# A change to a kernel

A Trainium2 kernel in raw Bass. Each change is traced through the code before it is run; then its result is given, and at the end why.

## The inputs

From the reference program:

~~~python
kernel_name = 'mk_seq_postln_d1_jaxref_r4_e3fa3f'
~~~

The reference program's inputs, by name, type and shape:

~~~text
L0_attn_x: float32 [4, 1024, 256]
L0_attn_w_wave: float32 [256, 24]
L0_attn_b_wave: float32 [24]
L0_attn_w_query: float32 [256, 128]
L0_attn_b_query: float32 [128]
L0_attn_key_weight: float32 [16]
L0_attn_w_se1: float32 [256, 64]
L0_attn_b_se1: float32 [64]
L0_attn_w_se2: float32 [64, 256]
L0_attn_b_se2: float32 [256]
L0_attn_w_out: float32 [256, 256]
L0_ffn_ln1_w: float32 [256]
L0_ffn_ln1_b: float32 [256]
L0_ffn_w_qkv: float32 [256, 768]
L0_ffn_w_proj: float32 [256, 256]
L0_ffn_ln2_w: float32 [256]
L0_ffn_ln2_b: float32 [256]
L0_ffn_gate_w: float32 [256, 8]
L0_ffn_gate_b: float32 [8]
L0_ffn_w1: float32 [8, 256, 1024]
L0_ffn_w2: float32 [8, 1024, 256]
~~~

## The kernel

This version passes the check below. Parts that the changes do not touch are left out, as marked.

~~~python
import concourse.bass as bass
from concourse import mybir
from contextlib import ExitStack
F32 = mybir.dt.float32
BF16 = mybir.dt.bfloat16
I32 = mybir.dt.int32
U16 = mybir.dt.uint16
ALU = mybir.AluOpType
ACT = mybir.ActivationFunctionType
AX = mybir.AxisListType
P = 128
B, L, C = 4, 1024, 256
TOKENS = B * L
# ... lines 14 to 22 left out
H, DK = 16, 16
E, HID = 8, 1024
# ... lines 25 to 35 left out
    def wait(self, n=None):
# ... lines 37 to 40 left out
def build(nc, io, dr):
    with ExitStack() as top:
# ... lines 43 to 56 left out
        opening = Opening(sem, lambda *a: sb(top, *a))
        with ExitStack() as wave:
# ... lines 59 to 66 left out
            wave_sampling(nc, sem, sb, ps, io, dr, ident, identb, par, weights, grid, gates, gate_loads, gates_in, opening)
# ... lines 68 to 73 left out
        yn, y_out = [sb(top, f"at_yn{i}", [P, 8, 2, 2 * DK]) for i in range(2)], [sem(f"at_y_out{i}") for i in range(2)]
        with ExitStack() as both:
            att = attention_buffers(sem, lambda *a: sb(both, *a))
            with ExitStack() as ctx:
                gate_and_project(nc, sem, lambda *a: sb(ctx, *a), lambda *a: ps(ctx, *a), io, dr, ident, gates, gates_in, opening, att)
# ... lines 79 to 81 left out
        expert, at = sb(top, "expert", [MT, 1], I32), sb(top, "tile_row", [MT, 1], I32)
        row, row_in = [sb(top, f"ex_row{i}", [P, ROW]) for i in range(8)], [sem(f"ex_row_in{i}") for i in range(8)]
        w1, w1_in = [sb(top, f"ex_w1{i}", [P, KC, HID]) for i in range(3)], [sem(f"ex_w1_in{i}") for i in range(3)]
        with ExitStack() as ctx:
            project_and_route(nc, sem, lambda *a: sb(ctx, *a), lambda *a: ps(ctx, *a), io, dr, ident, projs, projs_in, expert, at, first_in, first_loaded,
                              [(s, 32 * (B * H // 2 // 4)) for s in y_out], row, row_in, w1, w1_in, opening.residuals)
# ... lines 88 to 236 left out
def wave_sampling(nc, sem, sb, ps, io, dr, ident, identb, par, A, grid, gates, later, later_in, opening):
# ... lines 238 to 258 left out
    RING = 3
# ... lines 260 to 268 left out
    with ExitStack() as ctx:
        AT = [sb(ctx, f"ws_AT{q}", [P, HEADS, P]) for q in range(2)]
        KB = [opening.steps, sb(ctx, "ws_steps", [P, WTOT], BF16)]
        HB = sb(ctx, "ws_hit", [P, WTOT], BF16)
        HT = [opening.hits, sb(ctx, "ws_hitT", [P, NS + G, P], BF16)]
# ... lines 274 to 277 left out
        xb = [opening.x, sb(ctx, "ws_x", [P, BT, C])]
        xe = [opening.xe, sb(ctx, "ws_xe", [P, BT, WH, WD])]
# ... lines 280 to 284 left out
        squeezed, excited = pA[0][:, 0:opening.HALF], pA[1][:].rearrange("p (h k n) -> p h k n", h=2, k=KC)
# ... lines 286 to 290 left out
        ot_out = opening.out_stored
# ... lines 292 to 328 left out
        with nc.Block() as block, nc.allow_non_contiguous_dma(reason="per-channel vectors"):
            @block.sync
            def _(sp):
# ... lines 332 to 343 left out
                def open_gate():
# ... lines 345 to 347 left out
                    for i in range(2):
                        sp.dma_start(opening.oT[:, i, :, :], dr["outT"].rearrange("(k p) n -> p k n", p=P)[:, :, i * (G * P):(i + 1) * (G * P)]).then_inc(opening.o_in[i], 16)
                    sp.wait_ge(ready, READY0 + (2 * B - 1) * (WH * G))
                    sp.dma_start(opening.xc, io["L0_attn_x"].rearrange("b l c -> (b l) c")[0:G * P, :].rearrange("(t p) c -> p t c", p=P)).then_inc(opening.x_in, 16)
# ... lines 352 to 396 left out
            def _(a):
# ... lines 398 to 423 left out
                def unit(n, g, first, last):
                    for h in range(WH):
                        exps(n, g, h)
                        if h == 1 and not first:
                            drain(n - 1, 0)
                        if h == 5 and not first:
# ... lines 430 to 471 left out
                a.wait_ge(opening.se1, 1)
                nc.scalar.activation(opening.s1, squeezed, ACT.Silu, bias=gates[4][:, 0:1]).then_inc(opening.silu1, 1)
                a.wait_ge(opening.half, 1)
                a.wait_ge(opening.se2, opening.EXCITES)
                for k in range(KC):
                    nc.scalar.activation(opening.th[:, k, :].rearrange("p (h n) -> p h n", h=2), excited[:, :, k, :], ACT.Tanh,
                                         bias=opening.hb2[:, k:k + 1], scale=0.5).then_inc(opening.tanhed, 1)
                drain(2 * B - 1, 1)
            @block.vector
            def _(dve):
# ... lines 482 to 526 left out
                def unit(n, g, first, last):
# ... lines 528 to 610 left out
                v.tensor_scalar(opening.hb2[:], gates[5][:], 0.5, None, ALU.mult).then_inc(opening.half, 1)
                dve.wait_ge(opening.tanhed, KC)
                dve.wait_ge(opening.o_in[0], 16)
                v.scalar_tensor_tensor(out=opening.gated, in0=opening.th, scalar=1.0, in1=opening.oT[:, 0, :, :],
                                       op0=ALU.add, op1=ALU.mult).then_inc(opening.gate, 1)
            @block.tensor
            def _(pe):
# ... lines 618 to 672 left out
                def unit(n, g, first, last):
                    for q in range(UCH):
                        turn(n, g, q // NCH - 1 if q >= NCH else None, q % NCH)
                        if q in AT1 and not first:
# ... lines 677 to 708 left out
                pe.wait_ge(opening.o_in[0], 16)
                pe.wait_ge(free, 2 * B * UCH + 1)
                for k in range(KC):
                    for h in range(2):
                        last = nc.tensor.matmul(squeezed[h * SE:(h + 1) * SE, :], gates[0][:, k, :],
                                                opening.oT[:, 0, k, h * opening.HALF:(h + 1) * opening.HALF], start=(k == 0), stop=(k == KC - 1))
                last.then_inc(opening.se1, 1)
                for i in range(2):
                    products(2 * B - 1, 1, 1, i)
                pe.wait_ge(opening.silu1, 1)
                pe.wait_ge(free, 2 * B * UCH + 2)
                for k in range(KC):
                    for h in range(2):
                        nc.tensor.matmul(excited[:, h, k, :], gates[1][h * SE:(h + 1) * SE, k, :], opening.s1[h * SE:(h + 1) * SE, :],
                                         start=True, stop=True).then_inc(opening.se2, 1)
                for i in range(2, NJ):
                    products(2 * B - 1, 1, 1, i)
class Opening:
    T = 4
    N = T * P
    HALF = N // 2
    EXCITES = 2 * KC
    def __init__(self, sem, sb):
# ... lines 732 to 740 left out
        self.se1, self.silu1, self.se2, self.tanhed, self.gate = (sem("gp_" + n) for n in ("se1", "silu1", "se2", "tanh", "gated"))
        self.out_stored = [sem(f"ws_ot_out{i}") for i in range(2)]
class Scores:
    STACK = [(0, 0), (0, 1), (1, 0), (1, 1), (0, 2), (2, 0)]
    ROWS = DK * len(STACK)
    FULL = ROWS + 3
    RING = 4
# ... lines 748 to 753 left out
    LOADS = 2 * len(STACK) * 16
def attention_buffers(sem, sb):
    a = Scores()
    a.qst = [sb(f"at_q{i}", [a.FULL, 2, L], BF16) for i in range(a.RING)]
    a.kst = [sb(f"at_k{i}", [a.FULL, 2, L], BF16) for i in range(a.RING)]
    a.vst = [sb(f"at_v{i}", [P, BT, 2, 2 * DK]) for i in range(a.RING)]
# ... lines 760 to 765 left out
    a.one_rows, a.red, a.mxmm, a.topped, a.topT, a.split, a.rows_in = (sem("at_" + n) for n in (
        "ones", "reduced", "maxima", "top", "topT", "top_split", "top_rows"))
# ... lines 768 to 783 left out
def gate_and_project(nc, sem, sb, ps, io, dr, ident, weights, w_in, opening, att):
    T, N, HALF, EXCITES = opening.T, opening.N, opening.HALF, opening.EXCITES
    CHUNKS = TOKENS // N
    PARTS = 6
    wse1, wse2, wout, wqkv, bse1, bse2, ln_w, ln_b = weights
    hb2, oT, xc, s1, th, gated = opening.hb2, opening.oT, opening.xc, opening.s1, opening.th, opening.gated
# ... lines 790 to 792 left out
    seen, warm = sb("gp_seen", [P, 1]), sb("gp_warm", [P, 1])
# ... lines 794 to 797 left out
    vb = sb("gp_v", [P, T, H, 2 * DK])
# ... lines 799 to 803 left out
    FIRST = CHUNKS - att.MAXIMA // 8
    pQ = [ps(f"gp_pQ{i}", [P, N]) for i in range(3)]
    o_in, x_in = opening.o_in, opening.x_in
    se1, silu1, se2, tanhed, gate = opening.se1, opening.silu1, opening.se2, opening.tanhed, opening.gate
    ones, outed, silu3 = (sem("gp_" + n) for n in ("consts", "wout", "silu3"))
# ... lines 809 to 818 left out
    def ahead(eng, chunk):
        chunk(0, None, True)
        chunk(1, 0, True)
        for i in range(2, CHUNKS - 1):
            chunk(i, i - 1, True)
        chunk(CHUNKS - 1, CHUNKS - 2, False)
    with nc.Block() as block, nc.allow_non_contiguous_dma(reason="per-channel vectors"):
        @block.sync
        def _(sp):
            def load_sums(i):
                sp.wait_ge(se1, i)
                for stored in opening.out_stored:
                    sp.wait_ge(stored, 16 * (i + 1))
# ... lines 832 to 840 left out
            def store_v(c):
                sp.wait_ge(vd, c * 2 + 2)
                sp.dma_start(tokens(dr["v"], c), vb[:].rearrange("p t h d -> p t (h d)")).then_inc(v_out, 16)
            def load_scores(u):
# ... lines 845 to 848 left out
                def part(d, n):
                    return d[n, u * (2 * DK):(u + 1) * (2 * DK), 0:L].rearrange("(h d) n -> d h n", d=DK)
                for n, (pq, pk) in enumerate(att.STACK):
                    rows = slice(n * DK, (n + 1) * DK)
                    sp.dma_start(att.qst[u][rows, :, :], part(dr["qs"], pq)).then_inc(att.ld[u], 16)
                    sp.dma_start(att.kst[u][rows, :, :], part(dr["ks"], pk)).then_inc(att.ld[u], 16)
                sp.dma_start(att.vst[u][:].rearrange("p t h d -> p t (h d)"),
                             dr["v"][0:L, u * (4 * DK):(u + 1) * (4 * DK)].rearrange("(t p) n -> p t n", p=P)).then_inc(att.v_in[u], 16)
            def chunk(i, prev):
                if i + 1 < CHUNKS:
# ... lines 859 to 864 left out
                if i + 2 < CHUNKS:
# ... lines 866 to 873 left out
            for i in range(2, CHUNKS):
                chunk(i, i - 1)
            sp.wait_ge(att.split, att.TOPS)
            for n in range(3):
                sp.dma_start(att.qst[0][att.ROWS + n:att.ROWS + n + 1, :, :].rearrange("o h (t n) -> o (h t) n", t=BT),
                             att.top3[0][:, n, :]).then_inc(att.rows_in, 16)
            for q in range(4):
                store_split(CHUNKS - 1, q)
            store_v(CHUNKS - 1)
        @block.scalar
        def _(a):
# ... lines 885 to 889 left out
            def gate_out(i):
                if i:
                    a.wait_ge(gate, i)
# ... lines 893 to 904 left out
            def top(c, q):
                a.wait_ge(part, c * PARTS + q + 1)
                a.wait_ge(s_out[q], c * 16)
                a.activation(split[q][:, 0, :], pQ[q % 3][:], ACT.Copy, scale=DK ** -0.5 if q < 2 else 1.0).then_inc(hi, 1)
                a.wait_ge(left, c * 4 + q + 1)
                a.activation(split[q][:, 1, :], rest[q][:], ACT.Copy).then_inc(midd, 1)
            def values(c, q):
                a.wait_ge(part, c * PARTS + q + 1)
                a.wait_ge(v_out, c * 16)
                if c == 0:
                    a.wait_ge(ones, 3)
                a.copy(vb[:, 2 * (q - 4):2 * (q - 4) + 2, :, 0:DK],
# ... lines 917 to 934 left out
            for q in range(4):
                top(CHUNKS - 1, q)
            for q in range(4, 6):
                values(CHUNKS - 1, q)
            nc.scalar.activation(warm[:], hb2[:, 0:1], ACT.Exp)
        @block.vector
        def _(dve):
            v = nc.vector
            def remain(c, q):
# ... lines 944 to 946 left out
                v.scalar_tensor_tensor(out=rest[q][:], in0=pQ[q % 3][:], scalar=DK ** -0.5 if q < 2 else 1.0,
# ... lines 948 to 951 left out
            def gate_sums(i):
                dve.wait_ge(tanhed, i * KC + KC)
                if i:
                    dve.wait_ge(outed, i)
                v.scalar_tensor_tensor(out=gated, in0=th, scalar=1.0,
                                       in1=oT[:, bass.ds(i % 2, 1), :, :].rearrange("p o k n -> p (o k) n"), op0=ALU.add,
                                       op1=ALU.mult).then_inc(gate, 1)
            def peak(n):
                w, m = n // att.MAXIMA, n % att.MAXIMA
                dve.wait_ge(att.mxmm, n + 1)
                v.reduce_max(att.mx[w][:, m // 2, m % 2:m % 2 + 1], LATE[n % 3] if w else pM[:], AX.X).then_inc(att.red, 1)
            def peaks(i, first, last):
                if i >= FIRST:
                    for n in range(first, last):
                        peak((i - FIRST) * 8 + n)
            def split_tops():
                t = att.top3[0]
                dve.wait_ge(att.topT, 1)
                v.tensor_scalar(t[:, 0, :], negT, -1.0, None, ALU.mult).then_inc(att.split, 1)
                dve.wait_ge(att.split, 1)
                v.scalar_tensor_tensor(out=att.tail[:], in0=negT, scalar=-1.0, in1=t[:, 0, :], op0=ALU.mult, op1=ALU.subtract).then_inc(att.split, 1)
                dve.wait_ge(att.split, 2)
                v.tensor_copy(t[:, 1, :], att.tail[:]).then_inc(att.split, 1)
                dve.wait_ge(att.split, 3)
                v.tensor_tensor(t[:, 2, :], att.tail[:], t[:, 1, :], ALU.subtract).then_inc(att.split, 1)
            def chunk(i, prev, more):
                peaks(i, 0, 2)
                dve.wait_ge(silu3, i + 1)
                dve.wait_ge(x_in, i * 16 + 16)
                v.tensor_tensor(res[:], so[:], xc, ALU.add).then_inc(added, 1)
                dve.wait_ge(added, i + 1)
                for t in range(T):
                    v.bn_stats(st[:, t, :], res[:, t, :]).then_inc(stats, 1)
                dve.wait_ge(stats, i * T + T)
                v.tensor_copy(seen[:], st[:, T - 1, 0:1]).then_inc(waited, 1)
                for t in range(T):
                    v.bn_aggr(mv[:, t, :], st[:, t, :]).then_inc(aggred, 1)
                peaks(i, 2, 3)
                if prev is not None:
                    remain(prev, 0)
                peaks(i, 3, 4)
                if prev is not None:
                    remain(prev, 1)
                dve.wait_ge(inv, i * INV + 2)
                if i:
                    dve.wait_ge(y_out, i * 16)
                for t in range(T):
                    v.tensor_scalar(y0[:, t, :], res[:, t, :], mv[:, t, 0:1], rs[:, t:t + 1],
                                    ALU.subtract, ALU.mult).then_inc(y0d, 1)
                peaks(i, 4, 5)
                dve.wait_ge(inv, i * INV + INV)
                for t in range(T):
                    dve.wait_ge(y0d, i * T + t + 1)
                    v.tensor_scalar(n1[:, t, :], y0[:, t, :], rs2[:, t:t + 1], None, ALU.mult).then_inc(n1d, 1)
                if prev is not None:
                    low(prev, 0)
                    low(prev, 1)
                    remain(prev, 2)
                peaks(i, 5, 6)
                if more:
                    gate_sums(i + 1)
                peaks(i, 6, 7)
                if prev is not None:
                    remain(prev, 3)
                    low(prev, 2)
                    low(prev, 3)
                peaks(i, 7, 8)
            ahead(dve, chunk)
            dve.wait_ge(att.red, att.MAXIMA)
            v.tensor_tensor(att.top_[:], att.mx[0][:, :, 0], att.mx[0][:, :, 1], ALU.max).then_inc(att.topped, 1)
            split_tops()
            peak(att.MAXIMA)
            peak(att.MAXIMA + 1)
            for q in range(4):
                remain(CHUNKS - 1, q)
                if q:
                    low(CHUNKS - 1, q - 1)
                peak(att.MAXIMA + 2 + q)
            low(CHUNKS - 1, 3)
            for n in range(6, att.EARLY):
                peak(att.MAXIMA + n)
        @block.gpsimd
        def _(pool):
# ... lines 1035 to 1044 stand in the diff
                pool.wait_ge(n1d, i * T)
                c.link(g.tensor_tensor(ve[:], mv[:, :, 1], eps[:], ALU.add))
                c.link(g.tensor_tensor(rs[:], ve[:], power[:], ALU.pow))
                c.link(g.tensor_tensor(vn[:], mv[:, :, 1], rs[:], ALU.mult))
# ... lines 1049 to 1058 stand in the diff
        def _(pe):
            pe.wait_ge(w_in, WAITS)
            def parts(c, q):
                pe.wait_ge(zd, c * KC + KC)
                if q < 3:
                    pe.wait_ge(vd, c * 2)
                    pe.wait_ge(left, c * 4)
                else:
                    pe.wait_ge(left, c * 4 + q - 2)
                if q < 4:
                    for k in range(KC):
                        last = nc.tensor.matmul(pQ[q % 3][:], wqkv[:, k, q * P:(q + 1) * P], zT[:, k, :],
                                                start=(k == 0), stop=(k == KC - 1))
                else:
                    for t in range(2):
                        for k in range(KC):
                            tile = 2 * (q - 4) + t
                            last = nc.tensor.matmul(pQ[q % 3][:, t * C:(t + 1) * C], zT[:, k, tile * P:(tile + 1) * P],
                                                    wqkv[:, k, 2 * C:3 * C], start=(k == 0), stop=(k == KC - 1))
                last.then_inc(part, 1)
            def squeeze(i):
                pe.wait_ge(o_in[i % 2], i // 2 * 16 + 16)
                if i:
                    pe.wait_ge(silu1, i)
                if i >= 2:
                    pe.wait_ge(zd, (i - 1) * KC)
                for k in range(KC):
                    for h in range(2):
                        last = nc.tensor.matmul(pA[h * SE:(h + 1) * SE, 0, 0:HALF], wse1[:, k, :],
                                                oT[:, bass.ds(i % 2, 1), k, h * HALF:(h + 1) * HALF], start=(k == 0), stop=(k == KC - 1))
                last.then_inc(se1, 1)
            def excite(i):
                pe.wait_ge(silu1, i + 1)
                if i:
                    pe.wait_ge(silu3, i)
                for k in range(KC):
                    for h in range(2):
                        nc.tensor.matmul(pE[:, h, k, :], wse2[h * SE:(h + 1) * SE, k, :],
                                         s1[h * SE:(h + 1) * SE, :], start=True, stop=True).then_inc(se2, 1)
            def peak(n):
                w, m = n // att.MAXIMA, n % att.MAXIMA
                h, nt, kh = m // (2 * BT), m // 2 % BT, m % 2
                if m == 0:
                    pe.wait_ge(att.ld[w], att.LOADS)
                if w:
                    pe.wait_ge(silu3, CHUNKS)
                    if n % 3 == 0:
                        pe.wait_ge(att.split, 2)
                    if m >= 3:
                        pe.wait_ge(att.red, n - 2)
                elif n:
                    pe.wait_ge(att.red, n)
                nc.tensor.matmul(LATE[n % 3] if w else pM[:], att.qst[w][0:att.ROWS, h, nt * P:(nt + 1) * P],
                                 att.kst[w][0:att.ROWS, h, kh * N:(kh + 1) * N], start=True, stop=True).then_inc(att.mxmm, 1)
            def peaks(i, n):
                if i >= FIRST:
                    peak((i - FIRST) * 8 + n)
            def chunk(i, prev, more):
                pe.wait_ge(gate, i + 1)
                if prev is not None:
                    pe.wait_ge(silu3, i)
                for t in range(T):
                    if t == T // 2:
                        peaks(i, 0)
                    for k in range(KC):
                        last = nc.tensor.matmul(pO[:, t, :], gated[:, k, t * P:(t + 1) * P], wout[:, k, :],
                                                start=(k == 0), stop=(k == KC - 1))
                last.then_inc(outed, 1)
                peaks(i, 1)
                if prev is not None:
                    parts(prev, 0)
                peaks(i, 2)
                if more:
                    squeeze(i + 1)
                if prev is not None:
                    parts(prev, 1)
                    peaks(i, 3)
                    parts(prev, 2)
                peaks(i, 4)
                if more:
# ... lines 1139 to 1156 left out
            for q in range(PARTS):
                parts(CHUNKS - 1, q)
# ... lines 1159 to 1161 left out
def attention(nc, sem, sb, ps, io, dr, ident, w2, w_in, later, later_in, first_in, first_loaded, yn, y_out, att):
    UNITS = B * H // 2
    STACK, ROWS, FULL, RING, LOADS = att.STACK, att.ROWS, att.FULL, att.RING, att.LOADS
    PIECES, MAXIMA, TOPS, TURN, PER = att.PIECES, att.MAXIMA, att.TOPS, att.TURN, att.PER
    HALF = L // 2
    CHUNKS = TOKENS // HALF
# ... lines 1168 to 1170 left out
    qst, kst, vst, mx, top_, tail, top3 = att.qst, att.kst, att.vst, att.mx, att.top_, att.tail, att.top3
    ld, v_in, one_rows, red, mxmm = att.ld, att.v_in, att.one_rows, att.red, att.mxmm
# ... lines 1173 to 1178 left out
    pacc, pm = ps("at_pacc", [P, HALF]), ps("at_pm", [P, 8, 2, 2 * DK])
# ... lines 1180 to 1182 left out
    with nc.Block() as block, nc.allow_non_contiguous_dma(reason="per-channel vectors"):
# ... lines 1184 to 1205 left out
        def _(sp):
# ... lines 1207 to 1209 left out
            def load(i, u):
                b, pair = place(i, u)
                def part(d, n):
                    return d[n, bass.ds(pair * (2 * DK), 2 * DK), bass.ds(b * L, L)].rearrange("(h d) n -> d h n", d=DK)
                for n, (pq, pk) in enumerate(STACK):
                    rows = slice(n * DK, (n + 1) * DK)
                    sp.dma_start(qst[u][rows, :, :], part(dr["qs"], pq)).then_inc(ld[u], 16)
                    sp.dma_start(kst[u][rows, :, :], part(dr["ks"], pk)).then_inc(ld[u], 16)
                sp.dma_start(vst[u][:].rearrange("p t h d -> p t (h d)"),
                             dr["v"][bass.ds(b * L, L), bass.ds(pair * (4 * DK), 4 * DK)].rearrange("(t p) n -> p t n", p=P)).then_inc(v_in[u], 16)
            def store_top(w, u):
                sp.wait_ge(split, w * TOPS + TOPS)
                for n in range(3):
                    sp.dma_start(qst[u][ROWS + n:ROWS + n + 1, :, :].rearrange("o h (t n) -> o (h t) n", t=BT),
                                 top3[u % 2][:, n, :]).then_inc(rows_in, 16)
            def store_y(w, i, u):
                b, pair = place(i, u - 1)
                sp.wait_ge(yd, w + 1)
                y = dr["Y"][bass.ds(b * L, L), bass.ds(pair * (2 * DK), 4 * DK)].rearrange("(x t p) c -> x p t c", x=2, p=P)
# ... lines 1229 to 1231 left out
            def unit(w, i, u):
                first, left = isinstance(w, int) and w == 0, not isinstance(w, int) or w + 3 < UNITS
                if left and not first:
# ... lines 1235 to 1240 left out
                elif not first:
# ... lines 1242 to 1248 left out
            for done in [att.y0_out, att.v_out] + att.split_out:
                sp.wait_ge(done, 16 * CHUNKS)
# ... lines 1251 to 1279 left out
        def _(dve):
# ... lines 1281 to 1302 left out
            def invert(w):
                dve.wait_ge(oT, w + 1)
                v.reciprocal(rden[:], pm[:, :, :, DK]).then_inc(rd, 1)
            def normalise(w, i, u):
# ... lines 1307 to 1309 left out
                v.tensor_tensor(yn[u // 2][:, :, u % 2, :].rearrange("p t (h d) -> p t h d", h=2), pm[:, :, :, 0:DK],
                                rden[:].unsqueeze(3).to_broadcast([P, 8, 2, DK]), ALU.mult).then_inc(yd, 1)
            def unit(w, i, u):
                first = isinstance(w, int) and w == 0
                for s in range(BT):
                    ms = beside(w, u, s)
                    for n in range(PER):
                        if ms:
                            maximum(*ms[n])
                        if s == 2 and not first:
# ... lines 1320 to 1333 left out
        def _(pe):
            def maximum(w, u, m):
# ... lines 1336 to 1340 left out
                nc.tensor.matmul(pmx[bank(m)][:], qst[u][0:ROWS, h, nt * P:(nt + 1) * P],
                                 kst[u][0:ROWS, h, kh * HALF:(kh + 1) * HALF], start=True, stop=True).then_inc(mxmm, 1)
# ... lines 1343 to 1351 left out
            def scores(w, u, k):
# ... lines 1353 to 1355 left out
                nc.tensor.matmul(pst[bank(k)][:], kst[u][:, h, t * P:(t + 1) * P],
                                 qst[u][:, h, p * HALF:(p + 1) * HALF], start=True, stop=True).then_inc(scored, 1)
            def values(w, u, s):
# ... lines 1359 to 1361 left out
                for p in range(2):
                    for h in range(2):
                        at = (2 * p + h) * 2 * DK
                        last = nc.tensor.matmul(pacc[at:at + 2 * DK, :], vst[u][:, s, h, :],
                                                pt[(2 * s + p) % 4][:, h, :], start=(s == 0), stop=(s == BT - 1))
                last.then_inc(pv, 1)
            def unit(w, i, u):
                first = isinstance(w, int) and w == 0
                pe.wait_ge(rows_in, (w + 1) * 48)
                pe.wait_ge(v_in[u], (i + 1) * 16)
                for s in range(BT):
                    ms = beside(w, u, s)
                    k, n = 4 * s, 0
                    for what in ORDER:
# ... lines 1376 to 1382 left out
                        elif what == "V":
                            if s:
                                values(w, u, s - 1)
                            elif not first:
                                values(w - 1, (u - 1) % RING, BT - 1)
                            if s == 2 and not first:
# ... lines 1389 to 1391 left out
                            if s == TURN and turns(w):
                                if not first:
# ... lines 1394 to 1396 left out
            pe.wait_ge(one_rows, RING)
# ... lines 1398 to 1410 left out
def project_and_route(nc, sem, sb, ps, io, dr, ident, weights, w_in, expert, at, first_in, first_loaded, y_out, first_rows, rows_in, w1, w1_in, x2):
    SIZES = [4] * (TILES // 4 - 1) + [2, 2]
    FIRST = [sum(SIZES[:i]) for i in range(len(SIZES) + 1)]
    CHUNKS = len(SIZES)
    T = max(SIZES)
    N = T * P
# ... lines 1417 to 1421 left out
    RING = 4
    rows = [sb(f"pg_rows{i}", [P, T, ROW]) for i in range(RING)]
    logits = sb("pg_logits", [P, T, E])
    top1, eq, m8, first = sb("pg_max", [P, T]), sb("pg_eq", [P, T, E]), sb("pg_m8", [P, T, E]), sb("pg_first", [P, T])
    hot, lower, ones = sb("pg_hot", [P, T, E], BF16), sb("pg_lower", [P, P], BF16), sb("pg_ones", [P, P], BF16)
# ... lines 1427 to 1431 left out
    below, earlier = sb("pg_below", [MT, E, E]), sb("pg_earlier", [MT, E, E])
    begun, hops, gaps = (sb("pg_" + n, [MT, E]) for n in ("begun", "hops", "gaps"))
    js, js128, exf, atf, lastf = (sb("pg_" + n, [MT, 1]) for n in ("js", "js128", "exf", "atf", "lastf"))
    st, mv, seen = sb("pg_st", [P, T, 6]), sb("pg_mv", [P, T, 2]), sb("pg_seen", [P, 1])
# ... lines 1436 to 1445 left out
    turned, yTd, outed, added, stats, waited, aggred, rooted, inv, n2d, nT, zd, gated = (sem("pg_" + n) for n in (
        "turned", "yT", "projected", "added", "stats", "waited", "aggr", "root", "rstd", "n2", "n2T", "zT", "gate"))
# ... lines 1448 to 1453 left out
    def rounds():
        for i in range(CHUNKS + 2):
            yield (i if i < CHUNKS else None), (i - 1 if 0 < i <= CHUNKS else None), (i - 2 if i >= 2 else None)
    with nc.Block() as block, nc.allow_non_contiguous_dma(reason="per-channel vectors"):
        @block.sync
        def _(sp):
            for i in range(1, CHUNKS):
# ... lines 1461 to 1476 left out
            for i in range(CHUNKS - RING, CHUNKS):
# ... lines 1478 to 1481 left out
        def _(pool):
# ... lines 1483 to 1487 left out
            g.memset(ones[:], 1.0).then_inc(consts, 1)
# ... lines 1489 to 1494 left out
            g.affine_select(out=lower[:], in_=ones[:], compare_op=ALU.is_gt, fill=0.0, base=0,
# ... lines 1496 to 1522 left out
            for i in range(CHUNKS):
                send(i)
                if i and i - 1 + RING < CHUNKS:
                    number(i - 1 + RING)
        @block.scalar
        def _(a):
# ... lines 1529 to 1556 left out
            for i, prev, pp in rounds():
                if i is not None and i + 1 < CHUNKS:
# ... lines 1559 to 1565 left out
        def _(dve):
# ... lines 1567 to 1572 left out
            def route_chunk(i):
# ... lines 1574 to 1581 left out
                c.link(v.tensor_reduce(first[:, 0:n], m8[:, 0:n, :], AX.X, ALU.max))
                v.tensor_tensor(hot[:, 0:n, :], each_token(first, n), each_expert(back, n), ALU.is_equal).then_inc(hotd, 1)
# ... lines 1584 to 1639 left out
            dve.wait_ge(placed, CHUNKS)
# ... lines 1641 to 1661 left out
        def _(pe):
# ... lines 1663 to 1688 left out
            def count(i):
# ... lines 1690 to 1694 left out
                for t in range(n):
                    for b in range(t):
                        nc.tensor.matmul(pC[:, t, :], ones[:], hot[:, b, :], start=(b == 0), stop=False)
                    nc.tensor.matmul(pC[:, t, :], lower[:], hot[:, t, :], start=(t == 0), stop=True)
                for t in range(n):
                    last = nc.tensor.matmul(pC[:, T, :], ones[:], hot[:, t, :], start=(t == 0), stop=(t == n - 1))
                last.then_inc(counted, 1)
            def gate(i):
# ... lines 1703 to 1711 left out
            for i, prev, pp in rounds():
                if i is not None:
                    project(i)
                if pp is not None:
                    gate(pp)
                if i is not None and i + 1 < CHUNKS:
# ... lines 1718 to 1722 left out
def experts(nc, sem, sb, ps, io, dr, ident, w2, weights, expert, at, row, row_in, w1, w1_in):
    HC = HID // P
    ln_w, ln_b = weights[3:5]
    ROWS, WBUFS, OUTS = len(row), len(w1), 4
    xo = [sb(f"ex_out{i}", [P, C]) for i in range(OUTS)]
    x, st, mv, seen = sb("ex_x", [P, C]), sb("ex_st", [P, 6]), sb("ex_mv", [P, 2]), sb("ex_seen", [P, 1])
# ... lines 1729 to 1737 left out
    with nc.Block() as block:
        @block.sync
        def _(sp):
            def load_row(j):
                r = sp.value_load(at[j:j + 1, :], min_val=0, max_val=E * REGION - P)
                if j >= ROWS:
                    n = j - ROWS
                    sp.wait_ge(sent[n % 2], n // 2 * 16 + 16)
                sp.dma_start(row[j % ROWS][:], dr["routed"][bass.ds(r, P), :]).then_inc(row_in[j % ROWS], 16)
# ... lines 1747 to 1761 left out
        def _(pool):
# ... lines 1763 to 1766 left out
            for j in range(MT):
# ... lines 1768 to 1776 left out
                pool.indirect_dma_start(out=out, out_offset=bass.IndirectOffsetOnAxis(ap=row[j % ROWS][:, 2 * C:2 * C + 1].bitcast(I32), axis=0),
# ... lines 1778 to 1800 left out
        def _(dve):
            v = nc.vector
            def turn(j):
                dve.wait_ge(row_in[j % ROWS], j // ROWS * 16 + 16)
                if j >= 3:
                    dve.wait_ge(zd, (j - 1) * KC)
                z = row[j % ROWS][:, 0:C].rearrange("p (k c) -> p k c", k=KC)
# ... lines 1808 to 1814 left out
            for j in range(MT):
# ... lines 1816 to 1818 left out
                v.tensor_tensor(x[:], pY[:], row[j % ROWS][:, C:2 * C], ALU.add).then_inc(added, 1)
# ... lines 1820 to 1862 left out
SCRATCH = {
# ... lines 1864 to 1867 left out
    "v": ([TOKENS, H * 2 * DK], F32),
# ... lines 1869 to 1890 left out
~~~

## The check

Each version is built for the chip and then run in the instruction-level simulator with its race detector on. The run must end, and the outputs must be finite and agree with the reference within bounds. A version can fail by a data race, a semaphore race, a deadlock, NaN or inf, wrong values, a read of memory that it has not written, or a refusal by the build. The simulator fills memory that was never written with NaN and refuses most reads of bytes that still belong to an earlier tile. The race detector takes semaphore waits and drains, with what follows from them, as order. Queue order serves between TensorE's matmuls and transposes, except in the row-tile case below; on another engine it does not order a compute instruction's write after an earlier compute instruction's read, whatever the distance. It also counts as data races, when nothing orders them, two engines on one PSUM bank and 32-partition quadrant, reads included; two matmuls from different row tiles of one tiling mode into one bank and quadrant; and two Pool instructions in which different Q7 cores both read or both write the same 16 partitions, the cores being counted from each operand's start partition. A wait on an engine's compute instruction covers its earlier compute instructions. Most reads of SBUF or PSUM bytes last written under another tensor's name are refused, padding included.

## Change 1, to the kernel above

~~~diff
--- before.py
+++ after.py
@@ -1035,10 +1035,12 @@
             g = nc.gpsimd
             g.memset(eps[:], EPS).then_inc(ones, 1)
             g.memset(power[:], -0.5).then_inc(ones, 1)
-            for stored in opening.out_stored:
-                pool.wait_ge(stored, 16 * CHUNKS)
-            g.memset(vb[:, :, :, DK:2 * DK], 1.0).then_inc(ones, 1)
-            pool.wait_ge(ones, 3)
+            pool.wait_ge(ones, 2)
+            def one_rows(first):
+                last = first + att.RING // 2
+                for k in att.kst[first:last]:
+                    g.memset(k[att.ROWS:att.FULL, :, :], 1.0).then_inc(att.one_rows, 1)
+                pool.wait_ge(att.one_rows, last)
             def chunk(i):
                 c = Chain(pool, inv, i * INV)
                 pool.wait_ge(aggred, i * T + T)
@@ -1049,10 +1051,14 @@
                 c.link(g.tensor_tensor(ve[:], vn[:], rs[:], ALU.mult))
                 c.link(g.tensor_tensor(vn[:], ve[:], eps[:], ALU.add))
                 c.link(g.tensor_tensor(rs2[:], vn[:], power[:], ALU.pow))
+            one_rows(0)
             chunk(0)
-            for k in att.kst:
-                g.memset(k[att.ROWS:att.FULL, :, :], 1.0).then_inc(att.one_rows, 1)
-            pool.wait_ge(att.one_rows, att.RING)
+            for stored in opening.out_stored:
+                pool.wait_ge(stored, 16 * CHUNKS)
+            pool.wait_ge(gate, 2)
+            g.memset(vb[:, :, :, DK:2 * DK], 1.0).then_inc(ones, 1)
+            pool.wait_ge(ones, 3)
+            one_rows(att.RING // 2)
             for i in range(1, CHUNKS):
                 chunk(i)
         @block.tensor
~~~

### Trace

1. Hunks in order.
   - Hunk 1 removes the `out_stored` waits, the `vb` ones memset and `wait_ge(ones, 3)` from before `chunk(0)`. It adds `wait_ge(ones, 2)` and a helper `one_rows(first)`, which memsets rows 96..98 of `att.kst[first:last]`.
   - Hunk 2 calls `one_rows(0)` before `chunk(0)`. After it come the `out_stored` waits, a new `wait_ge(gate, 2)`, the `vb` memset, `wait_ge(ones, 3)` and `one_rows(2)`. The old loop over four `kst` goes.
   - Touched: SBUF `kst`, `vb`; semaphores `ones`, `one_rows`, `gate`, `out_stored`. No allocation and no PSUM change.

2. Helper arithmetic. RING = 4. `one_rows(0)` gives last = 2, slice 0:2, two increments and a wait for 2. `one_rows(att.RING // 2)` gives last = 4, slice 2:4, two more increments and a wait for 4. All four tensors are covered once. The final value 4 is what `pe.wait_ge(one_rows, RING)` in `attention` wants. ROWS = 16*6 = 96 and FULL = 99, so each operand is an SBUF bf16 memset on 3 partitions from 96, same as before. Closed.

3. `ones`. The `eps` and `power` memsets bring it to 2; Pool waits 2 before `chunk(0)` reads them. The Trainium skill warns that consecutive Pool instructions are no barrier between Q7 cores, and that wait is there. The third increment follows the wait, so only those two can meet threshold 2. Threshold 3 can be met only after the `vb` memset. Closed.

4. Does anything touch `vb` before the later memset? ACT `values(0, q)` has `if c == 0: a.wait_ge(ones, 3)` before `a.copy(vb[...0:DK])`. `store_v(0)` waits `vd >= 2`, after those copies. The ones columns are therefore written under the name `vb` before the DMA reads them. Both writes also touch disjoint columns. Closed.

5. Can `wait_ge(gate, 2)` deadlock? `gate` gets 1 in the opening block and 2 from `gate_sums(1)` in DVE `chunk(0)`. Before it DVE needs:
   - `inv` at 2 and at INV: Pool `chunk(0)`, queued before the new wait;
   - `outed >= 1`: PE `chunk(0)`, which needs `gate >= 1`;
   - `tanhed >= 2*KC`: PE `squeeze(1)` and `excite(1)`, then ACT tanh.

   ACT's chunk body is left out. Could ACT sit in `values(0, 4)`, waiting for `ones >= 3`, before that tanh? `values(0, 4)` waits `part >= 5`. Part 3 of chunk 0 waits `left >= 1`, and PE issues part 4 behind it. `left` follows DVE's work on chunk 0 projections, which starts in DVE `chunk(1)`, after `gate_sums(1)`. An ACT order with values first would already have hung the old program, so tanh comes first. No cycle through `ones`.

6. The later `out_stored` wait. Its increments come from stores begun in the opening block, and SP `load_sums` also waits on them; the stores do not depend on Pool `chunk(0)`. Threshold 16*8 per semaphore is unchanged. Pool `chunk(1)` needs `aggred` from DVE `chunk(1)`, also after `gate_sums(1)`, so the delayed Pool queue can still reach it. Middle trip i = 4 and last i = 7 are unchanged. Closed.

7. The removed order: `kst[0]` and `kst[1]` were written after `out_stored` and now are written before. `attention_buffers` allocates after the `wave` stack has closed, so its bytes may be old `ws_` bytes. Could a last store still read them? Store sources and preceding allocations are left out, so exact addresses cannot be formed. What prints: `qst` is 4 x 4096 B, `kst` 4 x 4096 B, `vst` 4 x 2048 B with BT = 8; then come further attention buffers, then `vb` of 8192 B. The old wait stood immediately ahead of the `vb` memset, while the `kst` memsets were placed later, behind `chunk(0)`. This points to `vb` as the tile over the store sources. Between the end of `kst[1]` and `vb` lie at least 8192 B of `kst[2:4]` and 8192 B of `vst` if allocation follows code order. Two output tiles of one [P, 2, 512] fp32 slab each would span 8192 B, too short to reach both. Those tile shapes are inferred from the `outT` view. The second half keeps its wait. This is likely clear, not proven.

8. `kst` against loads. `load_scores` writes rows 0..95; the memsets write 96..98, disjoint partitions. PE `peak` reads `0:att.ROWS`, also disjoint. Rows 96..98 are first read in `scores` after `one_rows >= 4`. Closed.

9. `vb` keeps both the `out_stored` waits and ACT's `ones` wait. The counts agree and no cycle is found. The riskiest access is the memset of `kst[0]` and `kst[1]` ahead of the store completions. The spacing in step 7 closes it only by inference; were it wrong, the first failure would be a data race. The forecast is a pass.

Verdict before the run: it passes the check (chance of passing: 77 in 100).

### Result

The version passed the check. It also gave the right result on a Trainium2 chip.

## Why change 1 passed

A near version failed with a data race:

~~~text
RaceCondition: Serialization hazard (Pool instruction with Q7 core 6 writing SBUF partitions 96-111 then Pool instruction with Q7 core 0 writing SBUF partitions 96-111): the earlier instruction is Pool instruction #128 and engine Pool is only synchronized with Pool instructions through #127 when the current instruction issues; two Q7 cores both reading, or both writing, the same 16 SBUF partitions at the same time can corrupt data and hang the Pool engine (seen on trn2 hardware). Make the Pool engine wait for the earlier instruction's completion before it issues the current one.
Earlier instruction:
[cut]
~~~

From that version to this one:

~~~diff
--- before.py
+++ after.py
@@ -1038,7 +1038,8 @@
             pool.wait_ge(ones, 2)
             def one_rows(first):
-                for k in att.kst[first:first + att.RING // 2]:
+                last = first + att.RING // 2
+                for k in att.kst[first:last]:
                     g.memset(k[att.ROWS:att.FULL, :, :], 1.0).then_inc(att.one_rows, 1)
-                pool.wait_ge(att.one_rows, first + att.RING // 2)
+                pool.wait_ge(att.one_rows, last)
             def chunk(i):
                 c = Chain(pool, inv, i * INV)
@@ -1057,6 +1058,6 @@
             pool.wait_ge(gate, 2)
             g.memset(vb[:, :, :, DK:2 * DK], 1.0).then_inc(ones, 1)
+            pool.wait_ge(ones, 3)
             one_rows(att.RING // 2)
-            pool.wait_ge(ones, 3)
             for i in range(1, CHUNKS):
                 chunk(i)
~~~

The easiest place to break is Pool's `vb` ones memset followed by `one_rows(att.RING // 2)`.

The `vb` memset starts at partition 0, so Q7 core 6 writes partitions 96-111. The `kst` memset starts at `att.ROWS` = 96, so core 0 writes partitions 96-98, in the same group of 16. The rule comes from the check and the message: Pool must wait for the earlier instruction when different cores write the same 16 partitions. Queue order is no barrier between the cores, as the Trainium skill's GPSIMD page also says.

Here `pool.wait_ge(ones, 3)` stands between the two memsets and can be met only once the `vb` memset has completed. The near version placed that wait after `one_rows(att.RING // 2)`, and its message names core 6 then core 0 on 96-111. The instructions themselves are cut, but apart from naming `last` the printed difference only moves that wait, so the pair is the `vb` memset and a `kst` memset of `one_rows(att.RING // 2)`, the first of which is on `kst[2]`.

The same crossing at `one_rows(0)`, after the `eps` and `power` memsets, is closed by `pool.wait_ge(ones, 2)`. Two `kst` memsets in a row both start at 96 and use the same core. In the earlier kernel `pool.wait_ge(ones, 3)` directly followed the `vb` memset. The near version on a chip: not run.

The trace in hindsight. The forecast was right, but the trace never examined the deciding hazard. Step 3 quoted the warning about Q7 cores only for the reads of `eps` and `power`, and treated `ones` at 3 as a count. Step 2 noted the start at 96 without mapping it to core 0. Step 9 named the `kst[0]` and `kst[1]` memsets ahead of the stores as the riskiest access, not the memset pair around `pool.wait_ge(ones, 3)`.

Step 5's argument against a deadlock holds with `left` at 1 and `part` at 5. Step 7 rested on left-out allocations and inferred tile shapes; the pass settles that doubt for the race detector, and its placement of the store tiles stays unconfirmed.

To carry over. When Pool memsets are reordered, map each operand's start partition to its Q7 cores, and check that a wait on the earlier write's completion stands between two writes in which different cores touch the same 16 partitions.
